# A change to a kernel

A Trainium2 kernel in raw Bass. Each change is traced through the code before it is run; then its result is given, and at the end why.

## The inputs

From the reference program:

~~~python
kernel_name = 'mk_adj_ffn_d2_adj_r2_1663c5'
~~~

The reference program's inputs, by name, type and shape:

~~~text
x: float32 [128, 64, 128]
adj: int32 [64, 64]
L0_gnn_w_qkv: float32 [128, 384]
L0_gnn_ln1_g: float32 [128]
L0_gnn_ln1_b: float32 [128]
L0_gnn_ln2_g: float32 [128]
L0_gnn_ln2_b: float32 [128]
L0_gnn_w1: float32 [128, 128]
L0_gnn_b1: float32 [128]
L0_gnn_w2: float32 [128, 128]
L0_gnn_b2: float32 [128]
L0_ffn_ln1_w: float32 [128]
L0_ffn_ln2_w: float32 [128]
L0_ffn_wq: float32 [128, 128]
L0_ffn_wk: float32 [64, 128]
L0_ffn_wv: float32 [64, 128]
L0_ffn_wo: float32 [128, 128]
L0_ffn_router_w: float32 [8, 128]
L0_ffn_w1: float32 [8, 341, 128]
L0_ffn_w2: float32 [8, 128, 341]
L0_ffn_w3: float32 [8, 341, 128]
L1_gnn_W1: float32 [128, 128]
L1_gnn_W2: float32 [128, 128]
L1_gnn_W3: float32 [128, 128]
L1_ffn_Wg: float32 [128, 8]
L1_ffn_bg: float32 [8]
L1_ffn_W1: float32 [8, 128, 512]
L1_ffn_b1: float32 [8, 512]
L1_ffn_W2: float32 [8, 512, 128]
L1_ffn_b2: float32 [8, 128]
~~~

## The kernel

This version passes the check below. Parts that the changes do not touch are left out, as marked.

~~~python
from collections import namedtuple
from contextlib import ExitStack
import concourse.bass as bass
from concourse import mybir
F32 = mybir.dt.float32
BF16 = mybir.dt.bfloat16
I32 = mybir.dt.int32
ALU = mybir.AluOpType
ACT = mybir.ActivationFunctionType
AX = mybir.AxisListType
FRAMES, NODES, C = 128, 64, 128
PAIRS = FRAMES // 2
PG = 4
GROUPS = PAIRS // PG
GT = PG * 128
PB = 2 * PG
EPS_LN = 1e-5
EPS_RMS = 1e-6
# ... lines 19 to 32 left out
ROW = C + 4
# ... lines 34 to 50 left out
        self.sem, self.per = sem, per
    def now(self, g, j=0):
        return self.sem, (g + 3) * self.per + (j + 1)
    def before(self, g, j=None, turns=1):
        return self.sem, (g + 3 - turns) * self.per + (self.per if j is None else j + 1)
def take_semaphore(ctx, nc, name):
    sem = ctx.enter_context(nc.semaphore(name))
# ... lines 58 to 74 left out
def turns(eng, first, last, body):
# ... lines 76 to 109 left out
def build(nc, A, out):
    TAKEN.clear()
    with ExitStack() as ctx:
        def sb(name, shape, dt=F32):
            return ctx.enter_context(nc.sbuf_tensor(name, shape, dt))
        x = sb("x", [128, PAIRS, C])
        ident = sb("ident", [128, 128])
# ... lines 117 to 141 left out
        psum = ctx.enter_context(nc.psum_tensor("psum", [128, 8, 512], F32))
# ... lines 143 to 180 left out
        vn = sb("vn", [128, PAIRS, C])
        T = Tables(ctx, nc)
        ahead = Ahead(ctx, nc, "ahead", max(A[n].shape[-1] for n in ("c_wall1", "c_wall2")))
        with ExitStack() as attention_ctx:
            sizes = dict(s=1024, pt=1024, v0=1088, v1=1088, y=GT, yT=GT, sq=GT, fT=GT)
            common = {n: attention_ctx.enter_context(nc.sbuf_tensor("common_" + n, [128, size], F32)) for n, size in sizes.items()}
# ... lines 187 to 195 left out
def norm_stats(dve, src, st, mv, ve, bn, agg, vs, g, eps, gate, waits=()):
    for w in waits:
        dve.wait_ge(*w)
    dve.sem_inc(gate.sem, 1)
    for p in range(PG):
        dve.bn_stats(st[:, p, :], src(p)).then_inc(bn.sem, 1)
    dve.wait_ge(*bn.now(g, PG - 1))
    dve.sem_inc(gate.sem, 1)
    for p in range(PG):
        dve.bn_aggr(mv[:, p, :], st[:, p, :]).then_inc(agg.sem, 1)
    dve.wait_ge(*agg.now(g, PG - 1))
    dve.tensor_scalar(ve[:, :], mv[:, :, 1], eps, None, ALU.add).then_inc(vs.sem, 1)
def phase_gnn0(nc, A, x, c, banks, behind, early, attention, common):
    ident, identb, half, maskb, adj, nobody = (c[n] for n in "ident identb half maskb adj nobody".split())
    with ExitStack() as ctx:
        def sb(name, shape, dt=F32):
            return ctx.enter_context(nc.sbuf_tensor("g0_" + name, shape, dt))
        def sig(name, per=1):
            return Signal(take_semaphore(ctx, nc, "g0_" + name), per)
# ... lines 215 to 226 left out
        off = [sb(f"off{i}", [128, PG]) for i in range(2)]
# ... lines 228 to 230 left out
        vs = [common[n][:, :].rearrange("m (f hp h2 d) -> m f hp h2 d", f=2 * PG, hp=4, h2=2) for n in ("v0", "v1")]
# ... lines 232 to 244 left out
        gate = sig("gate")
# ... lines 246 to 248 left out
        off_ready = sig("off_ready")
        mx_ready = sig("mx_ready", PG)
        s_ready = sig("s_ready", PG)
# ... lines 252 to 257 left out
        dve_signals = [bn0, ag0, ve0_ready, bn1, ag1, ve1_ready, bn2, ag2, ve2_ready, off_ready, mx_ready,
# ... lines 259 to 272 left out
        bT, bQ0, bQ1, bF, bS0, bS1, bPT, bO = banks
# ... lines 274 to 306 left out
        with nc.Block() as block:
# ... lines 308 to 317 left out
            def _(pe):
# ... lines 319 to 347 left out
                def head_v(i):
                    if not runs(i):
                        return
                    pe.wait_ge(*q_ready.now(i, 3))
                    wv = wqkv[:, 2 * C:3 * C].rearrange("c (hp h2 d) -> c hp h2 d", hp=4, h2=2)
                    for fr in range(2 * PG):
                        for h2 in range(2):
                            ins = pe.matmul(bQ0[64 * h2:64 * h2 + 64, 64 * fr:64 * fr + 64], xT[:, 64 * fr:64 * fr + 64],
                                            wv[:, :, h2, :], start=(fr == 0), stop=True, skip_group_check=True)
                    ins.then_inc(pe_v.sem, 1)
# ... lines 358 to 456 left out
            def _(act):
# ... lines 458 to 463 left out
                def head_xn(i):
# ... lines 465 to 469 left out
                    for p in range(PG):
                        act.activation(xn[i % 4][:, p, :], xp(i, p), ACT.Identity, bias=off[i % 2][:, p:p + 1],
                                       scale=rs0[i % 2][:, p:p + 1]).then_inc(xn_ready.sem, 1)
# ... lines 473 to 494 left out
                def head_v(i, b):
                    if not runs(i):
                        return
                    if i < 2:
                        act.wait_ge(v_zero, 3 * i + 3)
                    act.wait_ge(*pe_o.before(i, turns=2))
                    act.wait_ge(*pe_v.now(i))
                    bv = bQ0[:, :].rearrange("m (f hp d) -> m f hp d", f=2 * PG, hp=4)
                    for h2 in range(2):
                        r = slice(64 * h2, 64 * h2 + 64)
                        act.activation(vs[b][r, :, :, h2, 0:D0], bv[r, :, :, :], ACT.Copy).then_inc(v_ready.sem, 1)
# ... lines 506 to 555 left out
            def _(dve):
# ... lines 557 to 562 left out
                def head_off(i):
                    if not runs(i):
                        return
                    dve.wait_ge(*rs0_ready.now(i))
                    dve.wait_ge(*xn_ready.before(i, turns=2))
                    dve.scalar_tensor_tensor(out=off[i % 2][:, :], in0=mv0[:, :, 0], scalar=-1.0, in1=rs0[i % 2][:, :],
                                             op0=ALU.mult, op1=ALU.mult).then_inc(off_ready.sem, 1)
# ... lines 570 to 686 left out
            def _(pool):
# ... lines 688 to 732 left out
                def last_rs(i):
# ... lines 734 to 737 left out
                    pool.tensor_tensor(rs2[:, :], ve2[:, :], half[:, 0:PG], ALU.pow).then_inc(rs2_ready.sem, 1)
# ... lines 739 to 783 left out
class Routing:
    def __init__(self, ctx, nc, name, consts, state):
        def sb(n, shape, dt=F32):
            return ctx.enter_context(nc.sbuf_tensor(f"{name}_{n}", shape, dt))
        def sig(n, per=1):
            return Signal(take_semaphore(ctx, nc, f"{name}_{n}"), per)
# ... lines 790 to 795 left out
        self.both = sb("both", [128, PB, NE], BF16)
# ... lines 797 to 809 left out
        self.gate = sig("gate")
        self.landed = [take_semaphore(ctx, nc, f"{name}_landed{i}") for i in range(OUT)]
        self.dve_signals = [self.step, self.both_ready, self.d_ready, self.z_ready, self.pstep]
# ... lines 813 to 815 left out
    def tensor_logits(self, pe, bank, flatT, wr, g):
        half = g - BATCHES[batch_of(g)][0] // PG
        lo = NE * PG * half
# ... lines 819 to 835 left out
    def vector_choose(self, dve, t, bank, flat):
# ... lines 837 to 879 left out
        dve.wait_ge(*self.z_ready.before(t, turns=2))
        dve.wait_ge(*self.e_ready.before(t, turns=2))
        d = self.d[:, t % 2, 0:pairs, :]
        dve.tensor_tensor(d[:, :, NE], m[:, 1, :], m[:, 0, :], ALU.subtract).then_inc(self.d_ready.sem, 1)
        dve.tensor_tensor(d[:, :, 0:NE], lg, over_e(m[:, 0, :]), ALU.subtract).then_inc(self.d_ready.sem, 1)
    def scalar_exp(self, act, t, flat):
        d = self.d[:, t % 2, 0:BATCHES[t][1], :]
        act.wait_ge(*self.d_ready.now(t, 1))
        act.activation(flat[:, :, C], self.c["ids"][:, bass.ds(*BATCHES[t])], ACT.Copy).then_inc(self.e_ready.sem, 1)
        act.activation(flat[:, :, C + 2], d[:, :, NE], ACT.Exp).then_inc(self.e_ready.sem, 1)
        act.activation(d[:, :, 0:NE], d[:, :, 0:NE], ACT.Exp).then_inc(self.e_ready.sem, 1)
    def vector_z(self, dve, t, flat):
        dve.wait_ge(*self.e_ready.now(t, 2))
        dve.tensor_reduce(flat[:, :, C + 3], self.d[:, t % 2, 0:BATCHES[t][1], 0:NE], AX.X, ALU.add).then_inc(self.z_ready.sem, 1)
# ... lines 894 to 921 left out
    def pool_scatter(self, pool, t, first, last, flat, dest):
        pool.wait_ge(*self.pstep.now(t, 4))
        pool.wait_ge(*self.z_ready.now(t))
        pool.sem_inc(self.gate.sem, 1)
        for n in range(first, last):
# ... lines 927 to 930 left out
            pool.indirect_dma_start(out=dest, out_offset=bass.IndirectOffsetOnAxis(ap=self.pos[t % 2][:, k, p:p + 1], axis=0),
                                    in_=flat[:, p, :], in_offset=None).then_inc(self.landed[at % OUT], 16)
# ... lines 933 to 935 left out
class Tables:
# ... lines 937 to 939 left out
        def sb(n, shape, dt=F32):
            return ctx.enter_context(nc.sbuf_tensor("tab_" + n, shape, dt))
# ... lines 942 to 950 left out
        self.ei, self.off = sb("ei", [128, TILES]), sb("off", [128, TILES])
# ... lines 952 to 955 left out
    def vector(self, dve, c, base, counted):
# ... lines 957 to 960 left out
        ge, go, ei, off, rv, table = self.ge, self.go, self.ei, self.off, self.rv, self.table
# ... lines 962 to 993 left out
        for kind, lo, hi, ends in kinds:
            then(dve.tensor_tensor(ge[:, lo:hi, :], each_expert(iota[:, 0, lo:hi], hi - lo), each_tile(ends[:, :], hi - lo), ALU.is_ge))
        then(dve.tensor_reduce(ei[:, :], ge[:, :, :], AX.X, ALU.add))
        for kind, lo, hi, ends in kinds:
# ... lines 998 to 1004 left out
    def sync(self, sp, c, rows_in):
        nobody = c["nobody"]
        sp.wait_ge(self.chain, 1)
        for e in range(NE):
            row = sp.value_load(self.tail[0:1, e:e + 1], min_val=0, max_val=NE * CAP)
            sp.dma_start(rows_in[bass.ds(row, HALF), :], nobody[:, 2 * e, :]).then_inc(self.filled, 16)
        sp.wait_ge(self.filled, 16 * NE)
class SplitRouting:
    def __init__(self, ctx, nc, name, consts, base, bias):
        def sb(n, shape, dt=F32):
            return ctx.enter_context(nc.sbuf_tensor(f"{name}_{n}", shape, dt))
        def sig(n, per=1):
            return Signal(take_semaphore(ctx, nc, f"{name}_{n}"), per)
        self.c, self.base, self.bias = consts, base, bias
# ... lines 1019 to 1034 left out
        self.gate = sig("gate")
        self.landed = [take_semaphore(ctx, nc, f"{name}_landed{i}") for i in range(OUT)]
        self.dve_signals = [self.step, self.d_ready, self.pstep]
# ... lines 1038 to 1040 left out
    def tensor_logits(self, pe, bank, flatT, wr, g):
        half = g - BATCHES[batch_of(g)][0] // PG
        lo = NE * PG * half
# ... lines 1044 to 1060 left out
    def vector_choose(self, dve, t, bank):
# ... lines 1062 to 1097 left out
        dve.wait_ge(*self.e_ready.before(t, turns=2))
        dve.tensor_tensor(self.d[:, t % 2, 0:pairs], m[:, 1, :], m[:, 0, :], ALU.subtract).then_inc(self.d_ready.sem, 1)
    def scalar_exp(self, act, t, flat):
        act.wait_ge(*self.d_ready.now(t))
        act.activation(flat[:, :, C], self.c["ids"][:, bass.ds(*BATCHES[t])], ACT.Copy).then_inc(self.e_ready.sem, 1)
        act.activation(flat[:, :, C + 1], self.d[:, t % 2, 0:BATCHES[t][1]], ACT.Exp).then_inc(self.e_ready.sem, 1)
# ... lines 1104 to 1128 left out
    def pool_scatter(self, pool, t, first, last, flat, dest):
        pool.wait_ge(*self.pstep.now(t, 4))
        pool.wait_ge(*self.e_ready.now(t, 1))
        pool.sem_inc(self.gate.sem, 1)
        for n in range(first, last):
# ... lines 1134 to 1137 left out
            pool.indirect_dma_start(out=dest, out_offset=bass.IndirectOffsetOnAxis(ap=self.pos[t % 3][:, k, p:p + 1], axis=0),
                                    in_=flat[:, p, :], in_offset=None).then_inc(self.landed[at % OUT], 16)
# ... lines 1140 to 1142 left out
class SplitTables:
# ... lines 1144 to 1146 left out
        def sb(n, shape, dt=F32):
            return ctx.enter_context(nc.sbuf_tensor("stab_" + n, shape, dt))
# ... lines 1149 to 1158 left out
        self.ei, self.off = sb("ei", [128, 2, TILES_K]), sb("off", [128, 2, TILES_K])
# ... lines 1160 to 1162 left out
    def vector(self, dve, c, counted):
# ... lines 1164 to 1167 left out
        ge, go, ei, off, table = self.ge, self.go, self.ei, self.off, self.table
# ... lines 1169 to 1193 left out
        then(dve.tensor_tensor(own[:, :, 0:NE], first[:, :, 1:NE + 1], first[:, :, 0:NE], ALU.subtract))
        then(dve.tensor_tensor(left[:, :, :], th[:, :, :], own[:, :, 0:NE], ALU.subtract))
        summed(left, cumleft)
        then(dve.tensor_scalar(step[:, 0, :, :], tf[:, :, :], -2.0, float(HPE), ALU.mult, ALU.add))
        then(dve.scalar_tensor_tensor(out=step[:, 1, :, :], in0=own[:, :, 1:NE + 1], scalar=float(HPE), in1=th[:, :, :],
                                      op0=ALU.add, op1=ALU.subtract))
        for kind, lo, hi, ends in kinds:
            n_th = iota[:, 0, lo:hi]
            then(dve.tensor_tensor(ge[:, :, lo:hi, :], bass.AP(n_th.tensor, n_th.offset, [n_th.ap[0], [0, 2], [1, hi - lo], [0, NE]]),
                                   each_tile(ends[:, :, :], hi - lo), ALU.is_ge))
        then(dve.tensor_reduce(ei[:, :, :], ge[:, :, :, :], AX.X, ALU.add))
        for kind, lo, hi, ends in kinds:
            then(dve.tensor_tensor(go[:, :, lo:hi, :], ge[:, :, lo:hi, :], each_tile(step[:, kind, :, :], hi - lo), ALU.mult))
        then(dve.tensor_reduce(off[:, :, :], go[:, :, :, :], AX.X, ALU.add))
        for k in range(2):
            then(dve.tensor_scalar(off[:, k, FULL_K:TILES_K], off[:, k, FULL_K:TILES_K], own[:, k, 0:1], None, ALU.add))
        at, ex = [table[:, i, :].rearrange("t (k n) -> t k n", k=2) for i in range(2)]
        then(dve.tensor_tensor(at, off[:, :, :], iota[:, 1:3, :], ALU.add))
        then(dve.tensor_scalar(ex, ei[:, :, :], float(NE - 1), None, ALU.min))
    def sync(self, sp, c, rows_in):
        nobody = c["nobody"]
        sp.wait_ge(self.chain, 1)
        for k in range(2):
            for e in range(NE):
                row = sp.value_load(self.tail[0:1, k, e:e + 1], min_val=0, max_val=(LISTS - 1) * CAP)
                sp.dma_start(rows_in[bass.ds(row, HALF), :], nobody[:, 2 * e, 0:rows_in.shape[-1]]).then_inc(self.filled, 16)
        sp.wait_ge(self.filled, 16 * 2 * NE)
class Ahead:
# ... lines 1222 to 1226 left out
    def sync(self, sp, name, T, R, wall, rows_in):
        sp.wait_ge(T.chain, T.links)
        at = sp.value_load(T.table[0:1, 0, 0:1], min_val=0, max_val=T.lists * (CAP // HALF) - 2)
        if wall is not None:
            ex = sp.value_load(T.table[0:1, 1, 0:1], min_val=0, max_val=NE - 1)
            sp.dma_start(self.w[:, 0:wall.shape[-1]], wall[bass.ds(ex, 1), :, :].rearrange("a p n -> p (a n)")).then_inc(self.loaded[name], 16)
        for t in (LAST_BATCH - 1, LAST_BATCH):
            R.wait_landed(sp, t)
        sp.dma_start(self.xg[:, :, 0:rows_in.shape[-1]], rows_in.rearrange("(a p) c -> a p c", p=HALF)[bass.ds(at, 2), :, :].rearrange("a p c -> p a c"))\
# ... lines 1236 to 1238 left out
def attention_parts(ctx, nc, W, x, vn, psum, banks, c, T, state, dest, early, later, common, ahead, wall):
    ident, identb, half = c["ident"], c["identb"], c["half"]
    def sb(name, shape, dt=F32):
        return ctx.enter_context(nc.sbuf_tensor("a1_" + name, shape, dt))
    def sig(name, per=1):
        return Signal(take_semaphore(ctx, nc, "a1_" + name), per)
    FR = 2 * PG
    REP = H1 // KV1
    HQK = 2 * H1 + 2 * KV1
# ... lines 1248 to 1258 stand in the diff
    q = sb("q", [128, FR, REP, NODES])
    k = sb("k", [128, FR, KV1, NODES])
    vs = [sb(f"v{i}", [128, FR, KV1, D1 + 1]) for i in range(2)]
    s = common["s"][:, :].rearrange("n (u f k m) -> n u f k m", u=2, f=4, k=KV1)
# ... lines 1263 to 1267 left out
    sq = common["sq"][:, :].rearrange("n (p c) -> n p c", p=PG)
    flat = [common[n][:, 0:PB * ROW].rearrange("n (p c) -> n p c", p=PB) for n in ("v0", "v1")]
    fT = common["fT"]
    gate, act_gate = sig("gate"), sig("act_gate")
# ... lines 1272 to 1289 stand in the diff
    pool_signals = [root_ready]
    pe_hT, pe_p, pe_qk = sig("pe_hT"), sig("pe_p", 2), sig("pe_qk", 2)
    pe_s, pe_pt, pe_o = sig("pe_s", 2), sig("pe_pt", 2), sig("pe_o")
    pe_yT, pe_x, pe_fT = sig("pe_yT"), sig("pe_x"), sig("pe_fT")
    pe_signals = [pe_hT, pe_p, pe_qk, pe_s, pe_pt, pe_o, pe_yT, pe_x, pe_fT] + R.pe_signals
    bT, bP0, bP1, bR, bS0, bS1, bO0, bO1 = banks
    P_BANKS, S_BANKS, O_BANKS = [bP0, bP1], [bS0, bS1], [bO0, bO1]
    both_p = psum[:, 1:3, :]
    both_o = psum[:, 6:8, :]
    made = take_semaphore(ctx, nc, "a1_made")
# ... lines 1300 to 1314 stand in the diff
        dve.tensor_copy(c["tri"][:, :], c["tri32"][:, :]).then_inc(made, 1)
        dve.tensor_copy(causal[:, :], causal32[:, :]).then_inc(made, 1)
        dve.tensor_scalar(wqkv[:, :], wqkv[:, :], lnw[:, 0:1], None, ALU.mult).then_inc(made, 1)
        dve.tensor_scalar(state["base"][:, :], c["rev"][:, :], -float(CAP), float(NE * CAP), ALU.mult, ALU.add).then_inc(made, 1)
# ... lines 1319 to 1322 left out
    def open_dve(dve):
        open_signals(dve, dve_signals)
# ... lines 1325 to 1328 left out
    def xt(i, p):
        return x[:, bass.ds(i * PG + p, 1), :].rearrange("p a c -> p (a c)")
    def vt(i, p):
        return vn[:, bass.ds(i * PG + p, 1), :].rearrange("p a c -> p (a c)")
    def runs_root(g):
        return not isinstance(g, int) or runs(g + 2) or runs(g - 2)
    def tensor(pe, free_S, tail):
        def head_T(i):
            if not runs(i):
                return
            if i == 0:
                pe.wait_ge(*later)
                pe.wait_ge(made, 4)
                pe.wait_ge(setup, 9)
            if i > 3:
# ... lines 1344 to 1350 stand in the diff
                return
            pe.wait_ge(*q_ready.before(i))
            pe.wait_ge(*k_ready.before(i))
            pe.wait_ge(*hT_ready.now(i))
            for p in range(PG):
# ... lines 1356 to 1358 left out
                if p % 2:
                    ins.then_inc(pe_p.sem, 1)
        def turned_T(i):
# ... lines 1362 to 1364 left out
            pe.wait_ge(*r_ready.now(i, 3))
            for n in range(2):
                for p in range(PG):
                    ins = pe.transpose(P_BANKS[n][:, 128 * p:128 * p + 128], r[:, p, n, :], ident[:, :])
# ... lines 1369 to 1388 left out
        def probs_T(i, u):
            if not runs(i):
                return
            pe.wait_ge(*s_ready.now(i, u))
            for n in range(4):
                ins = pe.transpose(S_BANKS[u][:, 128 * n:128 * n + 128],
                                   s[:, u, n, :, :].rearrange("n k m -> n (k m)"), ident[:, :])
            ins.then_inc(pe_pt.sem, 1)
        def mix(i, b):
            if not runs(i):
                return
            pe.wait_ge(*x2_ready.before(i))
            pe.wait_ge(*y_ready.before(i))
            w = KV1 * (D1 + 1)
            for u in range(2):
                pe.wait_ge(*pt_ready.now(i, u))
                for p in range(2 * u, 2 * u + 2):
                    for n in range(REP):
                        for f in range(2):
                            ins = pe.matmul(O_BANKS[n][64 * f:64 * f + 64, w * p:w * p + w], pt[:, 2 * p + f, 64 * n:64 * n + 64],
                                            vs[b][:, 2 * p + f, :, :].rearrange("m k d -> m (k d)"),
                                            start=(p == 0), stop=True, skip_group_check=True)
            ins.then_inc(pe_o.sem, 1)
        def out_T(i):
# ... lines 1413 to 1416 left out
            else:
                pe.wait_ge(*fT_ready.before(i, turns=2))
            pe.wait_ge(*y_ready.now(i, 1))
            for p in range(PG):
                ins = pe.transpose(bT[:, 128 * p:128 * p + 128], y[:, p, :, :, :].rearrange("n r k d -> n (r k d)"),
                                   ident[:, :])
            ins.then_inc(pe_yT.sem, 1)
        def out_product(i):
# ... lines 1425 to 1427 left out
            for p in range(PG):
                ins = pe.matmul(bO0[:, 128 * p:128 * p + 128], yT[:, 128 * p:128 * p + 128], wo[:, :],
                                start=(p == 0), stop=True, skip_group_check=True)
            ins.then_inc(pe_x.sem, 1)
        def flat_T(i, b):
# ... lines 1433 to 1436 left out
            pe.wait_ge(*flat_ready.now(i, PG - 1))
            for p in range(PG):
                ins = pe.transpose(bT[:, 128 * p:128 * p + 128], flat[b // 2][:, PG * (b % 2) + p, 0:C], ident[:, :])
# ... lines 1440 to 1468 left out
        return step
    def scalar(act, tail):
        def head_T(i):
            if not runs(i):
# ... lines 1473 to 1486 stand in the diff
                    src = both_p[64 * f:64 * f + 64, :, 384 + D1 * kv:]
                    src = bass.AP(src.tensor, src.offset, [src.ap[0], src.ap[1], [2 * D1, 2], [1, D1]])
                    dst = vs[b][64 * kv:64 * kv + 64, :, kv, 0:D1]\
                        .rearrange("m (a p f) d -> m a p f d", a=2, p=2)[:, :, :, f, :]
                    act.activation(dst, src, ACT.Copy).then_inc(v_ready.sem, 1)
        def turned_T(i):
# ... lines 1493 to 1496 left out
            for n in range(REP):
                rows = slice(64 * n, 64 * n + 64)
                act.activation(q[rows, :, n, :], bP0[rows, :].rearrange("c (f n) -> c f n", f=FR), ACT.Copy)\
                   .then_inc(q_ready.sem, 1)
            act.wait_ge(*pe_qk.now(i, 1))
            for n in range(KV1):
                act.activation(k[:, :, n, :], bP1.rearrange("c (f n) -> c f n", f=FR), ACT.Copy,
                               scale=kvsel[:, n:n + 1]).then_inc(k_ready.sem, 1)
        def probs_T(i, u):
# ... lines 1506 to 1509 left out
            act.activation(pt[:, 4 * u:4 * u + 4, :].rearrange("m f n -> m (f n)"), S_BANKS[u][:, :], ACT.Exp, scale=float(D1) ** -0.5)\
               .then_inc(pt_ready.sem, 1)
        def out_T(i):
            if not runs(i):
                return
            act.wait_ge(*pe_yT.now(i))
            act.wait_ge(*pe_x.before(i))
            act.activation(yT[:, :], bT[:, :], ACT.Copy).then_inc(yT_ready.sem, 1)
# ... lines 1518 to 1532 stand in the diff
            for p in range(PG):
                act.activation(sq[:, p, :], vt(i, p), ACT.Square, accum_out=acc[:, p:p + 1]).then_inc(sq_ready.sem, 1)
        def out_flat(i, t, b):
            if not runs(i):
                return
            act.wait_ge(*root_ready.now(i + 4))
# ... lines 1539 to 1545 stand in the diff
            act.wait_ge(*pe_fT.now(i))
            act.wait_ge(*R.pe_logits.before(i))
            act.activation(fT[:, :], bT[:, :], ACT.Copy, scale=ln2w[:, 0:1]).then_inc(fT_ready.sem, 1)
        def step(g, b, h):
            head_T(g + 1)
            out_T(g - 1)
            t = batch_due(g, 4)
            if t is not None:
                R.scalar_exp(act, t, batch_rows(flat, t))
            if g == 0:
                tail(1)
# ... lines 1557 to 1568 stand in the diff
        return step
    def vector(dve, x_ready, tail):
# ... lines 1571 to 1589 stand in the diff
            src = P_BANKS[a][:, 0:HQK * D1].rearrange("t (h d) -> t h d", h=HQK)
            dve.wait_ge(*pe_p.now(i, a))
            if a == 0:
                dve.wait_ge(*r_ready.before(i))
            cs, sn = rope[:, 0, :], rope[:, 1, :]
            dve.tensor_tensor(t1[:, a, :, :], src, bass.AP(cs.tensor, cs.offset, [cs.ap[0], [0, HQK], [1, D1]]), ALU.mult)\
               .then_inc(turned.sem, 1)
            for n in range(2):
                lo, hi = slice(16 * n, 16 * n + 16), slice(16 - 16 * n, 32 - 16 * n)
                t = sn[:, lo]
                dve.tensor_tensor(t2[:, a, :, lo], src[:, :, hi],
                                  bass.AP(t.tensor, t.offset, [t.ap[0], [0, HQK], [1, 16]]), ALU.mult)\
                   .then_inc(turned.sem, 1)
        def rotated(i, a):
            if not runs(i):
                return
            dve.wait_ge(*turned.now(i, 3 * a + 2))
            if a == 0:
                dve.wait_ge(*pe_qk.before(i))
            for n in range(2):
# ... lines 1610 to 1612 left out
                dve.tensor_tensor(r[:, 2 * a:2 * a + 2, n, :].rearrange("t p (j d) -> t p j d", j=2), halves(t1), halves(t2),
                                  ALU.add).then_inc(r_ready.sem, 1)
        def soft(i, u):
# ... lines 1616 to 1620 left out
            dve.wait_ge(*s_ready.before(i, u))
            dve.tensor_reduce(m, sv, AX.X, ALU.max).then_inc(mx_ready.sem, 1)
            dve.wait_ge(*mx_ready.now(i, u))
            dve.wait_ge(*pe_pt.before(i, u))
            dve.tensor_tensor(s[:, u, :, :, :].rearrange("n f k m -> n (f k) m"), sv,
                              bass.AP(m.tensor, m.offset, [m.ap[0], [1, 4 * KV1], [0, NODES]]), ALU.subtract)\
               .then_inc(s_ready.sem, 1)
        def norm(i):
# ... lines 1629 to 1633 left out
            dve.reciprocal(rc[:, :, :], ov[:, :, :, D1]).then_inc(rc_ready.sem, 1)
# ... lines 1635 to 1638 left out
                dve.tensor_tensor(y[:, :, n, :, :], ov[:, n, :, 0:D1].rearrange("n (p k) d -> n p k d", k=KV1),
                                  bass.AP(m.tensor, m.offset, [m.ap[0], [KV1, PG], [1, KV1], [0, D1]]), ALU.mult)\
                   .then_inc(y_ready.sem, 1)
        def out_x2(i):
# ... lines 1643 to 1650 stand in the diff
            dve.wait_ge(*sq_ready.now(i, PG - 1))
            if not isinstance(i, int) or i > 0:
                dve.wait_ge(*root_ready.now(i + 3))
            dve.tensor_scalar(pin[:, 2, :], acc[:, :], 1.0 / C, EPS_RMS, ALU.mult, ALU.add).then_inc(ms_ready.sem, 1)
        def step(g, b, h):
# ... lines 1656 to 1660 left out
            soft(g, 1)
            if g == 0:
                tail(2)
            t = batch_due(g, 4)
# ... lines 1665 to 1671 stand in the diff
            rotated(g + 1, 1)
            out_x2(g - 1)
            t = batch_due(g, 3)
            if t is not None:
                R.vector_choose(dve, t, bR, batch_rows(flat, t))
# ... lines 1677 to 1683 left out
        return step
    def gpsimd(pool):
        def roots(g):
            if not runs_root(g):
# ... lines 1688 to 1700 stand in the diff
            if u is not None and BATCHES[u][1] == PB:
                R.pool_scatter(pool, u, 6, 16, batch_rows(flat, u), dest)
            if t is not None:
                R.pool_scatter(pool, t, 0, 6 if BATCHES[t][1] == PB else 2 * PG, batch_rows(flat, t), dest)
        return step
    def scalar_end(act):
        act.activation(ahead.probe[:, :], ident[:, 0:1], ACT.Silu)
# ... lines 1708 to 1716 left out
def phase_experts(nc, banks, c, T, state, rows_in, rows_out, wall, name, x, late, scale, ahead):
    chunks, HID = CH1, HID1
    NK = len(chunks)
    NW = wall.shape[-1]
    W2 = 2 * HID
    ident = c["ident"]
    with ExitStack() as ctx:
        def sb(n, shape, dt=F32):
            return ctx.enter_context(nc.sbuf_tensor(f"{name}_{n}", shape, dt))
        def sig(n, per=UN):
            return Signal(take_semaphore(ctx, nc, f"{name}_{n}"), per)
        def raw(n):
            return take_semaphore(ctx, nc, f"{name}_{n}")
# ... lines 1730 to 1744 left out
        h_ready = sig("h_ready", UN * NK)
# ... lines 1746 to 1748 left out
        gate, read_gate = raw("gate"), raw("read_gate")
        list_halves = rows_in.rearrange("(a p) c -> a p c", p=HALF)
        HPE = CAP // HALF
        bT, bY = banks[0], banks[7]
# ... lines 1753 to 1769 left out
        with nc.Block() as block:
            @block.sync
            def _(sp):
                def read(g, j):
# ... lines 1774 to 1779 left out
                    sp.dma_start(w[j][:, 0:NW], wall[bass.ds(ex, 1), :, :].rearrange("a p n -> p (a n)")).then_inc(loaded[j], 16)
                    n = halves(g, j)
                    sp.dma_start(xg[j][:, 0:n, :], list_halves[bass.ds(at, n), :, :].rearrange("a p c -> p a c")).then_inc(loaded[j], 16)
# ... lines 1783 to 1790 left out
            def _(pool):
                def body(g):
                    for j in range(tiles_in(g)):
                        pool.wait_ge(*y_ready.now(g, j))
                        pool.wait_ge(*dst_ready.now(g, 3 * j + 2))
                        pool.sem_inc(gate, 1)
# ... lines 1797 to 1806 left out
            def _(pe):
# ... lines 1808 to 1816 left out
                def up(g, j):
                    pe.wait_ge(*xT_ready.now(g, j))
                    pe.wait_ge(*h_ready.now(g, NK * (j - 2) + NK - 1))
# ... lines 1820 to 1826 left out
                def down(g, j):
                    jj = j % UN
                    pe.wait_ge(*h_ready.now(g, NK * j + NK - 1))
# ... lines 1830 to 1851 left out
            def _(act):
                open_signals(act, [xT_ready, act_done])
                def x_T(g, j):
# ... lines 1855 to 1857 left out
                    act.activation(xT[j % 2][:, 0:rows], bT[:, 0:rows], ACT.Copy, scale=scale[:, 0:1]).then_inc(xT_ready.sem, 1)
                def body(g, last=False):
                    n = tiles_in(g)
                    for j in range(n):
                        rows = HALF * halves(g, j)
                        for k, (c0, cn) in enumerate(chunks):
                            act.wait_ge(*pe_up.now(g, NK * j + k))
                            act.wait_ge(*h_ready.now(g, NK * (j - 2) + k))
# ... lines 1866 to 1874 left out
            def _(dve):
# ... lines 1876 to 1885 left out
                def late_add(g, j):
                    xt = x[:, bass.ds(g * UN + j, 1), :]
                    dve.tensor_tensor(xt, xt, late[:, bass.ds(g * UN + j, 1), :], ALU.add)
                def body(g, first=False, adds=True):
                    for j in range(tiles_in(g)):
# ... lines 1891 to 1893 left out
                        for k, (c0, cn) in enumerate(chunks):
                            dve.wait_ge(*act_done.now(g, NK * j + k))
                            dve.wait_ge(*pe_down.now(g, j - 2))
                            dve.tensor_tensor(hT[j % 2][0:cn, k, 0:rows], up_banks[j % 2][k][0:cn, TILE:TILE + rows],
                                              sg[j % 2][0:cn, k, 0:rows], ALU.mult).then_inc(h_ready.sem, 1)
# ... lines 1899 to 1914 left out
                def row_share(g, j):
# ... lines 1916 to 1919 left out
                    dve.tensor_scalar(out_, row[:, :, C + 1], rv[:, bass.ds(g * UN + j, 1)], None, ALU.is_equal).then_inc(sr.sem, 1)
# ... lines 1921 to 1925 left out
                    dve.reciprocal(sum_, sum_).then_inc(sr.sem, 1)
# ... lines 1927 to 1940 left out
class Combine:
    def __init__(self, ctx, nc, name, rows, depth=2):
# ... lines 1943 to 1947 left out
        self.gate = take_semaphore(ctx, nc, f"{name}_gate")
        self.dve_signals = [self.mixed]
    def fetch(self, eng, turn):
        for b in range(self.depth):
            g = turn * self.depth + b
            if not isinstance(turn, int) or turn > 0:
                eng.wait_ge(*self.mixed.before(g, turns=self.depth))
            eng.sem_inc(self.gate, 1)
            for k in range(2):
                eng.dma_start(self.ys[b][:, k, :, :], self.rows[:, k, bass.ds(g * PG, PG), :]).then_inc(self.landed[b], 16)
# ... lines 1958 to 1964 left out
def phase_gnn1(nc, W, x, banks, c, T, rows1, dest, ahead, wall, out_dram, resident, tile_w):
    ident, identb, half, adj = c["ident"], c["identb"], c["half"], c["adj"]
    with ExitStack() as ctx:
        def sb(name, shape, dt=F32):
            return ctx.enter_context(nc.sbuf_tensor("g1_" + name, shape, dt))
        def sig(name, per=1):
            return Signal(take_semaphore(ctx, nc, "g1_" + name), per)
        w1, w2, w3, wg, bg = (W[n] for n in "w1 w2 w3 wg bg".split())
        mask = sb("mask", [128, NODES], BF16)
        st = sb("st", [128, 2, PG, 6])
        mv0, mv1 = [sb(f"mv0{i}", [128, PG, 2]) for i in range(2)], sb("mv1", [128, PG, 2])
        ve, rs = sb("ve", [128, 2, PG]), sb("rs", [128, 2, PG])
# ... lines 1977 to 1987 left out
        flat = [sb(f"flat{i}", [128, PB, ROW2]) for i in range(3)]
        fT = sb("fT", [128, GT])
        setup = take_semaphore(ctx, nc, "g1_setup")
# ... lines 1991 to 1996 left out
        bn, part, vs = [sig("bn0", PG), sig("bn1", PG)], [sig("part0", PG), sig("part1", PG)], [sig("vs0"), sig("vs1")]
# ... lines 1998 to 2000 left out
        flat_ready = sig("flat_ready", PG)
        gate = sig("gate")
        dve_signals = bn + part + vs + [xn_ready, e_steps, rc_ready, x3_ready, flat_ready]\
# ... lines 2004 to 2011 left out
        bT, bH1, bH2, bH3, bE, bO0, bO1, bR = banks
        own, turned = bE[:, 0:256], bE[:, 256:512]
        with nc.Block() as block:
            @block.gpsimd
            def _(pool):
                pool.memset(h3[:, :, C:C + 1], 1.0).then_inc(setup, 1)
# ... lines 2018 to 2029 left out
        def xt(i, p):
            return x[:, bass.ds(i * PG + p, 1), :].rearrange("p a c -> p (a c)")
        with nc.Block() as block:
            @block.tensor
            def _(pe):
                def head_T(i):
                    if not runs(i):
                        return
                    pe.wait_ge(*fT_ready.before(i, turns=2))
# ... lines 2039 to 2091 left out
                def flat_T(i):
# ... lines 2093 to 2096 left out
                    pe.wait_ge(*flat_ready.now(i, PG - 1))
# ... lines 2098 to 2120 left out
            def _(act):
                def head_xT(i):
# ... lines 2123 to 2126 left out
                    act.activation(xT[:, :], bT[:, :], ACT.Copy).then_inc(xT_ready.sem, 1)
                def head(i):
                    if not runs(i):
                        return
                    for n, (bank, h) in enumerate([(bH1, h1), (bH2, h2)]):
                        act.wait_ge(*pe_h.now(i, n))
                        act.wait_ge(*pe_e.before(i))
                        act.activation(h[:, :], bank[:, :], ACT.Copy).then_inc(h12_ready.sem, 1)
                def head_h3(i):
# ... lines 2136 to 2139 left out
                    act.activation(h3[:, :, 0:C], bH3[:, :].rearrange("m (p c) -> m p c", p=PG), ACT.Copy).then_inc(h3_ready.sem, 1)
                def mixed_out(i):
                    if not runs(i):
                        return
                    for n, bank in enumerate([bO0, bO1]):
# ... lines 2145 to 2147 left out
                        for u in range(2):
                            act.activation(o[:, 2 * u + n, :], ov[:, u, 0:C], ACT.Relu, scale=rc[:, 2 * n + u:2 * n + u + 1]).then_inc(o_ready.sem, 1)
                def scores_own(i):
# ... lines 2151 to 2154 left out
                    act.activation(e0[:, :, :].rearrange("n p m -> n (p m)"), own, ACT.Copy, scale=0.2).then_inc(own_ready.sem, 1)
                def probs_T(i):
# ... lines 2157 to 2160 left out
                    act.activation(pt[:, :, :].rearrange("m q n -> m (q n)"), turned, ACT.Exp).then_inc(pt_ready.sem, 1)
                def flat_T(i):
# ... lines 2163 to 2166 left out
                    act.activation(fT[:, :], bT[:, :], ACT.Copy).then_inc(fT_ready.sem, 1)
# ... lines 2168 to 2181 left out
            def _(dve):
# ... lines 2183 to 2190 left out
                def head_xn(i):
# ... lines 2192 to 2195 left out
                    for p in range(PG):
                        dve.tensor_scalar(xn[:, p, :], xt(i, p), mv0[i % 2][:, p, 0:1], rs[:, 0, p:p + 1],
                                          ALU.subtract, ALU.mult).then_inc(xn_ready.sem, 1)
# ... lines 2199 to 2312 left out
def phase_last(nc, banks, c, T, rows_in, out_rows, resident, w, ahead):
    chunks, HID = CH2, HID2
    NK = len(chunks)
    NW = resident.shape[-1]
    ident = c["ident"]
    with ExitStack() as ctx:
        def sb(n, shape, dt=F32):
            return ctx.enter_context(nc.sbuf_tensor(f"m2_{n}", shape, dt))
        def sig(n, per=UN):
            return Signal(take_semaphore(ctx, nc, f"m2_{n}"), per)
        def raw(n):
            return take_semaphore(ctx, nc, f"m2_{n}")
# ... lines 2325 to 2335 left out
        xT_ready, h_ready = sig("xT_ready"), sig("h_ready", UN * NK)
        y_ready, yw_ready, w_ready = sig("y_ready"), sig("yw_ready"), sig("w_ready")
        share_ready = sig("share_ready", 4 * UN)
        gate, read_gate = raw("gate"), raw("read_gate")
        list_halves = rows_in.rearrange("(a p) c -> a p c", p=HALF)
        bT, bY = banks[0], banks[7]
# ... lines 2342 to 2369 left out
        with nc.Block() as block:
# ... lines 2371 to 2444 left out
            def _(act):
# ... lines 2446 to 2452 left out
                def body(g, k):
                    for j in range(UN):
                        rows = HALF * halves(g, j)
                        for n, (c0, cn) in enumerate(chunks):
# ... lines 2457 to 2460 left out
                            act.activation(hT[j % 2][0:cn, n, 0:rows], bank[0:cn, TILE * (n % 2):TILE * (n % 2) + rows], ACT.Gelu,
                                           bias=w[j][:, b1:b1 + 1]).then_inc(h_ready.sem, 1)
# ... lines 2463 to 2577 left out
~~~

## The check

Each version is built for the chip and then run in the instruction-level simulator with its race detector on. The run must end, and the outputs must be finite and agree with the reference within bounds. A version can fail by a data race, a semaphore race, a deadlock, NaN or inf, wrong values, a read of memory that it has not written, or a refusal by the build. The simulator fills memory that was never written with NaN and refuses most reads of bytes that still belong to an earlier tile. The race detector takes semaphore waits and drains, with what follows from them, as order. Queue order serves between TensorE's matmuls and transposes, except in the row-tile case below; on another engine it does not order a compute instruction's write after an earlier compute instruction's read, whatever the distance. It also counts as data races, when nothing orders them, two engines on one PSUM bank and 32-partition quadrant, reads included; two matmuls from different row tiles of one tiling mode into one bank and quadrant; and two Pool instructions in which different Q7 cores both read or both write the same 16 partitions, the cores being counted from each operand's start partition. A wait on an engine's compute instruction covers its earlier compute instructions. Most reads of SBUF or PSUM bytes last written under another tensor's name are refused, padding included.

## Change 1, to the kernel above

~~~diff
--- before.py
+++ after.py
@@ -1248,11 +1248,12 @@
     wqkv, kvsel, wo, wr, lnw, ln2w, rope, causal32 = (W[n] for n in "wqkv kvsel wo wr lnw ln2w rope causal32".split())
     causal = sb("causal", [128, NODES], BF16)
     st, mv = sb("st", [128, PG, 6]), sb("mv", [128, PG, 2])
-    pin, root = sb("pin", [128, 3, PG]), sb("root", [128, 3, PG])
-    inv = sb("inv", [128, PG])
+    ve, inv = sb("ve", [128, PG]), sb("inv", [128, PG])
+    pin, roots_of = sb("pin", [128, 3, PG]), [sb(f"root{i}", [128, 3, PG]) for i in range(4)]
+    off = [sb(f"off{i}", [128, PG]) for i in range(2)]
     acc = sb("acc", [128, PG])
     cube = sb("cube", [128, 3, PG])
-    h = sb("h", [128, PG, C])
+    hs = [sb(f"h{i}", [128, PG, C]) for i in range(3)]
     hT = sb("hT", [128, GT])
     t1, t2 = [sb(n, [128, 2, HQK, D1]) for n in ("t1", "t2")]
     r = sb("r", [128, PG, 2, 128])
@@ -1272,18 +1273,18 @@
     setup = take_semaphore(ctx, nc, "a1_setup")
     R = Routing(ctx, nc, "a1r", c, state)
     T.signals(ctx, nc, "a1t")
-    bn, part, vs_ready, inv_ready, in_ready = sig("bn", PG), sig("part", PG), sig("vs"), sig("inv"), sig("in")
-    vn_ready = sig("vn_ready", PG)
+    bn, part, vs_ready, inv_ready, in_ready = sig("bn", PG), sig("part", PG), sig("vs"), sig("inv"), sig("in", 2)
+    off_ready = sig("off_ready")
     turned, r_ready = sig("turned", 6), sig("r_ready", 4)
     mx_ready, s_ready = sig("mx_ready", 2), sig("s_ready", 2)
     rc_ready, y_ready = sig("rc_ready"), sig("y_ready", 2)
-    x2_ready, ms_ready = sig("x2_ready"), sig("ms_ready")
-    dve_signals = [bn, part, vs_ready, inv_ready, in_ready, vn_ready, turned, r_ready, mx_ready, s_ready,
+    x2_ready, ms_ready = sig("x2_ready", PG), sig("ms_ready")
+    dve_signals = [bn, part, vs_ready, inv_ready, in_ready, off_ready, turned, r_ready, mx_ready, s_ready,
                    rc_ready, y_ready, x2_ready, ms_ready] + R.dve_signals
     hT_ready, v_ready, pt_ready = sig("hT_ready"), sig("v_ready", 4), sig("pt_ready", 2)
     q_ready, k_ready = sig("q_ready", 2), sig("k_ready", 2)
     yT_ready, fT_ready = sig("yT_ready"), sig("fT_ready")
-    h_ready, sq_ready, flat_ready = sig("h_ready", PG), sig("sq_ready", PG), sig("flat_ready", PG)
+    h_ready, sq_ready, flat_ready = [sig(n, PG) for n in ("h_ready", "sq_ready", "flat_ready")]
     act_signals = [hT_ready, v_ready, pt_ready, q_ready, k_ready, yT_ready, fT_ready,
                    h_ready, sq_ready, flat_ready] + R.act_signals
     root_ready = sig("root_ready")
@@ -1300,15 +1301,16 @@
     def prepare_pool(pool):
         pool.wait_ge(early["const"], 16 * 6)
         pool.memset(c["ones"][:, :], 1.0).then_inc(setup, 1)
-        pool.memset(cube[:, :, :], -0.5).then_inc(setup, 1)
+        pool.memset(cube[:, 0, :], 0.5).then_inc(setup, 1)
+        pool.memset(cube[:, 1:3, :], -0.5).then_inc(setup, 1)
         pool.memset(q[:, :, :, :], 0.0).then_inc(setup, 1)
         for i in range(2):
             pool.memset(vs[i][:, :, :, :], 0.0).then_inc(setup, 1)
-        pool.wait_ge(setup, 5)
+        pool.wait_ge(setup, 6)
         for kv in range(KV1):
             for i in range(2):
                 pool.memset(vs[i][64 * kv:64 * kv + 64, :, kv, D1:D1 + 1], 1.0).then_inc(setup, 1)
-        pool.wait_ge(setup, 9)
+        pool.wait_ge(setup, 10)
     def prepare_dve(dve):
         dve.wait_ge(*later)
         dve.wait_ge(early["const"], 16 * 6)
@@ -1344,7 +1346,7 @@
                 pe.wait_ge(*fT_ready.before(i, turns=4))
             pe.wait_ge(*h_ready.now(i, PG - 1))
             for p in range(PG):
-                ins = pe.transpose(bT[:, 128 * p:128 * p + 128], h[:, p, :], ident[:, :])
+                ins = pe.transpose(bT[:, 128 * p:128 * p + 128], hs[i % 3][:, p, :], ident[:, :])
             ins.then_inc(pe_hT.sem, 1)
         def project(i):
             if not runs(i):
@@ -1473,14 +1475,14 @@
                 return
             if i == 0:
                 act.wait_ge(*later)
-                act.wait_ge(setup, 9)
+                act.wait_ge(setup, 10)
             act.wait_ge(*pe_hT.now(i))
             act.wait_ge(*pe_p.before(i))
             act.activation(hT[:, :], bT[:, :], ACT.Copy).then_inc(hT_ready.sem, 1)
         def head_v(i, b):
             if not runs(i):
                 return
-            act.wait_ge(*turned.now(i, 5))
+            act.wait_ge(*pe_p.now(i, 1))
             act.wait_ge(*pe_o.before(i, turns=2))
             for f in range(2):
                 for kv in range(KV1):
@@ -1518,15 +1520,16 @@
         def head_h(i):
             if not runs(i):
                 return
-            act.wait_ge(*root_ready.now(i))
-            act.wait_ge(*vn_ready.now(i, PG - 1))
-            act.wait_ge(*pe_hT.before(i))
+            act.wait_ge(*off_ready.now(i))
+            act.wait_ge(*pe_hT.before(i, turns=3))
+            act.wait_ge(*x2_ready.before(i, turns=3))
             for p in range(PG):
-                act.activation(h[:, p, :], vt(i, p), ACT.Copy, scale=root[:, 1, p:p + 1]).then_inc(h_ready.sem, 1)
+                act.activation(hs[i % 3][:, p, :], xt(i, p), ACT.Identity, bias=off[i % 2][:, p:p + 1],
+                               scale=roots_of[i % 4][:, 1, p:p + 1]).then_inc(h_ready.sem, 1)
         def out_squares(i):
             if not runs(i):
                 return
-            act.wait_ge(*x2_ready.now(i))
+            act.wait_ge(*x2_ready.now(i, PG - 1))
             act.wait_ge(*ms_ready.before(i))
             act.wait_ge(*sq_ready.before(i))
             act.sem_inc(act_gate.sem, 1)
@@ -1539,7 +1542,7 @@
             R.wait_block(act, i // 2 - 2)
             act.sem_inc(act_gate.sem, 1)
             for p in range(PG):
-                act.activation(flat[b // 2][:, PG * (b % 2) + p, 0:C], vt(i, p), ACT.Copy, scale=root[:, 2, p:p + 1]).then_inc(flat_ready.sem, 1)
+                act.activation(flat[b // 2][:, PG * (b % 2) + p, 0:C], vt(i, p), ACT.Copy, scale=roots_of[i % 4][:, 2, p:p + 1]).then_inc(flat_ready.sem, 1)
         def flat_T(i):
             if not runs(i):
                 return
@@ -1557,12 +1560,12 @@
             out_flat(g - 2, h - 1, (b - 2) % 4)
             if g == 0:
                 tail(2)
+            head_v(g + 1, 1 - b % 2)
             flat_T(g - 2)
             probs_T(g, 0)
             probs_T(g, 1)
             if g == -1:
                 tail(0)
-            head_v(g + 1, 1 - b % 2)
             turned_T(g + 1)
             head_h(g + 2)
             out_squares(g - 1)
@@ -1571,19 +1574,20 @@
         def head_stats(i):
             if not runs(i):
                 return
-            norm_stats(dve, lambda p: xt(i, p), st, mv, pin[:, 0, :], bn, part, vs_ready, i, EPS_LN, gate,
+            norm_stats(dve, lambda p: xt(i, p), st, mv, ve, bn, part, vs_ready, i, EPS_LN, gate,
                        [root_ready.before(i), x_ready.now(i, 2)])
             dve.wait_ge(*vs_ready.now(i))
-            dve.reciprocal(inv[:, :], pin[:, 0, :]).then_inc(inv_ready.sem, 1)
+            dve.reciprocal(inv[:, :], ve[:, :]).then_inc(inv_ready.sem, 1)
+            dve.tensor_scalar(pin[:, 1, :], ve[:, :], 1.0 + EPS_RMS, -EPS_LN, ALU.mult, ALU.add).then_inc(in_ready.sem, 1)
             dve.wait_ge(*inv_ready.now(i))
-            dve.tensor_scalar(pin[:, 1, :], inv[:, :], -EPS_LN, 1.0 + EPS_RMS, ALU.mult, ALU.add).then_inc(in_ready.sem, 1)
-        def head_vn(i):
+            dve.tensor_scalar(pin[:, 0, :], inv[:, :], -EPS_LN, 1.0 + EPS_RMS, ALU.mult, ALU.add).then_inc(in_ready.sem, 1)
+        def head_off(i):
             if not runs(i):
                 return
             dve.wait_ge(*root_ready.now(i))
-            for p in range(PG):
-                dve.tensor_scalar(vt(i, p), xt(i, p), mv[:, p, 0:1], root[:, 0, p:p + 1],
-                                  ALU.subtract, ALU.mult).then_inc(vn_ready.sem, 1)
+            dve.wait_ge(*h_ready.before(i, turns=2))
+            dve.scalar_tensor_tensor(out=off[i % 2][:, :], in0=mv[:, :, 0], scalar=-1.0,
+                                     in1=roots_of[i % 4][:, 1, :], op0=ALU.mult, op1=ALU.mult).then_inc(off_ready.sem, 1)
         def rotate(i, a):
             if not runs(i):
                 return
@@ -1643,8 +1647,11 @@
             if not runs(i):
                 return
             dve.wait_ge(*pe_x.now(i))
-            vg = vn[:, bass.ds(i * PG, PG), :]
-            dve.tensor_tensor(vg, bO0.rearrange("n (p c) -> n p c", p=PG), vg, ALU.add).then_inc(x2_ready.sem, 1)
+            dve.wait_ge(*h_ready.now(i, PG - 1))
+            dve.wait_ge(*root_ready.now(i))
+            for p in range(PG):
+                dve.scalar_tensor_tensor(out=vt(i, p), in0=hs[i % 3][:, p, :], scalar=roots_of[i % 4][:, 0, p:p + 1],
+                                         in1=bO0[:, C * p:C * p + C], op0=ALU.mult, op1=ALU.add).then_inc(x2_ready.sem, 1)
         def out_ms(i):
             if not runs(i):
                 return
@@ -1665,7 +1672,7 @@
             if t is not None:
                 R.vector_rows(dve, t, bR)
                 R.vector_z(dve, t, batch_rows(flat, t))
-            head_vn(g + 2)
+            head_off(g + 2)
             rotate(g + 1, 0)
             rotate(g + 1, 1)
             rotated(g + 1, 0)
@@ -1688,13 +1695,14 @@
                 return
             lo, hi = (0 if runs(g + 2) else 2), (3 if runs(g - 2) else 2)
             if runs(g + 2):
-                pool.wait_ge(*in_ready.now(g + 2))
-                pool.wait_ge(*vn_ready.before(g + 2))
-                pool.wait_ge(*h_ready.before(g + 2))
+                pool.wait_ge(*in_ready.now(g + 2, 1))
+                pool.wait_ge(*h_ready.before(g + 2, turns=4))
+                pool.wait_ge(*off_ready.before(g + 2, turns=4))
+                pool.wait_ge(*x2_ready.before(g + 2, turns=4))
             if runs(g - 2):
                 pool.wait_ge(*ms_ready.now(g - 2))
-                pool.wait_ge(*flat_ready.before(g - 2))
-            pool.tensor_tensor(root[:, lo:hi, :], pin[:, lo:hi, :], cube[:, lo:hi, :], ALU.pow).then_inc(root_ready.sem, 1)
+                pool.wait_ge(*flat_ready.before(g - 2, turns=4))
+            pool.tensor_tensor(roots_of[(g + 2) % 4][:, lo:hi, :], pin[:, lo:hi, :], cube[:, lo:hi, :], ALU.pow).then_inc(root_ready.sem, 1)
         def step(g, b, h):
             roots(g)
             t, u = batch_due(g, 4), batch_due(g, 5)
~~~

### Trace

1. The hunks in order.
- Buffers: new `ve`, four `roots_of`, two `off`, three `hs` in place of `root` and `h`.
- Signals: `in` per 2, `off_ready` replaces `vn_ready`, `x2_ready` per PG.
- `prepare_pool`: `cube` is set by two memsets, so `setup` counts 6 and then 10.
- PE `head_T` transposes `hs[i % 3]` into `bT`.
- ACT `head_T` waits `setup, 10`. ACT `head_v` waits `pe_p.now(i, 1)` instead of `turned.now(i, 5)`; it reads `both_p = psum[:, 1:3, :]`.
- `head_h` reads `xt`, `off[i % 2]`, `roots_of[i % 4][:, 1]`, writes `hs[i % 3]`. `out_squares` waits `x2_ready.now(i, PG - 1)`.
- `out_flat` scales with `roots_of[i % 4][:, 2]`.
- ACT `step`: `head_v(g + 1)` moves ahead of `flat_T(g - 2)` and `probs_T(g, u)`.
- DVE `head_stats` writes `ve`, `inv`, `pin[:, 1]`, `pin[:, 0]`; `head_off` replaces `head_vn`.
- `out_x2` writes `vt` from `hs`, `roots_of[:, 0]` and `bO0`.
- DVE `step` calls `head_off(g + 2)`.
- Pool `roots` has new waits and writes `roots_of[(g + 2) % 4]`.

2. Arithmetic. Let ve = var + EPS_LN. Before, vn = (x − mean)·ve^−0.5 and h = vn·(1 + EPS_RMS − EPS_LN/ve)^−0.5, so h = (x − mean)·(ve(1 + EPS_RMS) − EPS_LN)^−0.5. After, `pin[:, 1]` = ve(1 + EPS_RMS) − EPS_LN with exponent −0.5, and h = x·root1 + off with off = −mean·root1: the same h. `pin[:, 0]` = 1 + EPS_RMS − EPS_LN/ve with exponent 0.5, and h·root0 = (x − mean)·ve^−0.5 = vn. `out_x2` adds `bO0` to that, with one PSUM input only. The values agree.

3. `setup`. Pool increments: ones 1, cube 2, q 1, vs 2, giving 6; with KV1 = 2 (`k_ready` per 2) four more give 10. Pool and ACT wait for 10. PE `head_T` still holds `pe.wait_ge(setup, 9)`. That line lies in the unchanged part, and 9 is now one short of the total. Increments 7 to 10 come from four memsets with no wait between them. The Trainium skill, GPSIMD Engine Reference, says consecutive Pool instructions are not a barrier between cores. Whether PE starts after `pool.wait_ge(setup, 10)` depends on the block structure, which is left out. For the data: PE reads `q` and `vs` only after ACT's `q_ready` and `v_ready`, and ACT's `head_T(0)` waits for 10 before `head_v(0)` and `turned_T(0)`.

4. `roots_of` slots. `roots(g)` writes slot (g + 2) % 4: rows 0 and 1 for group g + 2, row 2 for group g − 2, and (g − 2) % 4 = (g + 2) % 4. `out_flat(i)` waits `root_ready.now(i + 4)`, which is `roots(i + 2)`, writer of slot (i + 4) % 4 = i % 4. For i = 5, `roots(7)` writes slot 1, and `out_flat(5)` reads slot 1. Overwrite: `roots(4)` writes slot 2, last read by `head_h(2)`, `head_off(2)` and `out_x2(2)`; `before(6, turns=4)` is the last increment of group 2 on `h_ready`, `off_ready` and `x2_ready`. Row 2 of slot 2 was read by `out_flat(-2)`, which does not run; for g = 8, `flat_ready.before(6, turns=4)` covers `out_flat(2)` on slot 2. Each reader is covered. `out_x2(g - 2)` runs in DVE step g − 1, and `roots(g)` also waits `ms_ready.now(g - 2)`, which follows `out_x2(g - 2)` through `sq_ready`, so no new cycle forms.

5. `hs` and `off`. `head_h(5)` writes `hs[2]`, last read by PE `head_T(2)` and `out_x2(2)`; `pe_hT.before(5, turns=3)` and `x2_ready.before(5, turns=3)` name group 2. `head_h(g + 2)` thus waits for `out_x2(g - 1)` in DVE step g, which needs `pe_x(g - 1)` and so ACT `out_T(g - 1)`, earlier in ACT step g. `head_off(5)` writes `off[1]` after `h_ready.before(5, turns=2)`, group 3. `head_h` reaches `roots_of` through `off_ready`, which follows `root_ready.now(i)`. These close.

6. `ve`, `inv`, `pin`. `ve` is written by `norm_stats` and read by both `reciprocal` and the `pin[:, 1]` line after `vs_ready.now(i)`. The next write waits `root_ready.before(i)`, which follows `in_ready.now(i - 1, 1)` on Pool; that wait covers the earlier DVE reads. `mv` read by `head_off(i)` and rewritten by `bn_aggr(i + 1)`: the wait on `bn.now` is on a later DVE instruction and covers it, given the order in DVE `step`, part of which is left out.

7. `head_v` against `rotate`. `P_BANKS = [bP0, bP1]`, and from the order of `banks` these are taken as banks 1 and 2, matching `both_p = psum[:, 1:3, :]`. ACT reads `both_p[64 * f:64 * f + 64, :, 384 + D1 * kv:]`: both banks, partitions 0–63 for f = 0 and 64–127 for f = 1, all four quadrants. DVE `rotate(i, a)` reads `P_BANKS[a][:, 0:HQK * D1]` on all 128 partitions, three instructions per a, after `pe_p.now(i, a)`. The Trainium skill, PSUM — Partial Sum Buffer, states that two engines on one bank and quadrant collide even read against read and at disjoint columns; the check counts the same. Before the change `turned.now(i, 5)` was the sixth increment, the last `rotate(i, 1)` read, and put ACT after DVE. Is there another order now?

8. ACT after DVE? For i = 0 (ACT step −1): `head_T(0)` waits `later`, `setup`, `pe_hT(0)`, `pe_p.before(0)`; `out_T`, `out_flat`, `flat_T`, `probs_T` do not run for negative groups. `head_v(0)` waits `pe_p.now(0, 1)` = 3·2 + 2 = 8 and `pe_o.before(0, turns=2)`, an opening value. `pe_p(0)` comes from `project(0)`, which precedes `rotate(0, ·)`. None of these follows `turned`.

9. DVE after ACT? `rotate(0, 0)` waits `pe_p.now(0, 0)` = 7 and `r_ready.before(0)`; `rotate(0, 1)` waits `pe_p` 8, the very increment that frees `head_v(0)`. Before them in DVE step −1 stands `head_off(1)`, waiting `root_ready.now(1)` and `h_ready.before(1, turns=2)`, an opening value. `roots(-1)` waits only on DVE's `in_ready` and opening values. No line waits on `v_ready` on DVE. So ACT's reads of banks 1 and 2 and DVE's `rotate(0, 1)` read of bank 2 start from one increment with no order between them. Middle trip, i = 8: `head_off(9)` waits `h_ready` of group 7, issued in ACT step 5, well before `head_v(8)` in step 7. Last trip, i = 15: `head_off(16)` does not run. The pair is unordered in every group.

10. Remaining: PE `turned_T(i)` writes `P_BANKS` after `r_ready.now(i, 3)`; any wait there on `v_ready` is in lines left out. SBUF grows by two `hs` of 2 KiB each plus small tiles; the total cannot be formed.

11. Weighing. The numbers and the new slot waits hold. The stale `setup, 9` wait is one short of the total. The bank conflict between ACT `head_v(0)` and DVE `rotate(0, a)` on banks 1 and 2 lacks an ordering on every schedule and arises in the first group. The forecast is a data race on PSUM.

Verdict before the run: it fails with a data race (chance of passing: 4 in 100).

### Result

The version failed with a data race.

~~~text
PsumBankConflict: PSUM bank conflict (core 0): Activation READ(psum) and the earlier DVE READ(psum) both use PSUM bank 1, partitions 0-31, and nothing orders them: the earlier instruction is DVE instruction #857 and engine Activation is only synchronized with DVE instructions through #847.
Prior Instruction I-7356 : DVE TensorTensor out=[dt.float32@a1_t2_set+16:[[768, 128], [32, 12], [1, 16]]] in=[dt.float32@psum_set+512:[[4096, 128], [32, 12], [1, 16]], dt.float32@W_rope_set+48:[[64, 128], [0, 12], [1, 16]]] op=AluOpType.mult  update:S[a1_turned]++1
Current Instruction I-4756 : ACT Activation wait:S[a1_pe_o]>=2 out=[dt.float32@a1_v0_set:[[528, 64], [132, 4], [1, 32]]] in=[dt.float32@psum_set+896:[[4096, 64], [512, 2], [64, 2], [1, 32]], 0, 1, 0] func=ActivationFunctionType.Copy  update:S[a1_v_ready]++1
~~~

## Trying a fix

Steps 7 to 9 found it: `I-4756` is `head_v(0)` (`a1_pe_o` at 2), `I-7356` the `rotate(0, 0)` read, both on bank 1. `rotate` must follow `v_ready`, which keeps the early `head_v`. Step 3's stale `setup, 9` is mended too.

~~~diff
--- before.py
+++ after.py
@@ -1342,5 +1342,5 @@
                 pe.wait_ge(*later)
                 pe.wait_ge(made, 4)
-                pe.wait_ge(setup, 9)
+                pe.wait_ge(setup, 10)
             if i > 3:
                 pe.wait_ge(*fT_ready.before(i, turns=4))
@@ -1596,4 +1596,5 @@
             if a == 0:
                 dve.wait_ge(*r_ready.before(i))
+                dve.wait_ge(*v_ready.now(i, 3))
             cs, sn = rope[:, 0, :], rope[:, 1, :]
             dve.tensor_tensor(t1[:, a, :, :], src, bass.AP(cs.tensor, cs.offset, [cs.ap[0], [0, HQK], [1, D1]]), ALU.mult)\
~~~

All four `head_v` reads now end before the first `rotate` read of either bank, and `rotate(i, 1)` follows in the DVE queue. The message puts `head_v(0)` behind DVE only through #847, before `rotate`, so group 0 has no cycle. The risk is a deadlock in a later step: PE's unprinted order must give `pe_p` before it waits for the ACT work now behind `head_v`. Pool reaches 10 on `setup`, so that wait ends. Chance of passing: 76 in 100.

The patched version passed the check.

The run confirms that the added `v_ready.now(i, 3)` wait closes the conflict without a deadlock; the patched version was not run on a chip. It cures the fault and keeps the early `head_v`, but gives up starting `rotate` before those copies end. Restoring `turned.now(i, 5)` in `head_v` is another place. The `setup, 10` hunk was not tested alone, and no run showed `setup, 9` to be a fault.

## Why change 1 failed

The deciding rule is the check's and agrees with the Trainium skill, PSUM — Partial Sum Buffer: two engines on one bank and quadrant collide, reads and disjoint columns included. By that page, overlapping reads on a chip raise `PSUM_COLLISION` and mostly return wrong data (not run here). Before the change, the wait on `turned` in `head_v` protected these copies, since it followed the last `rotate` read; `pe_p` proves only that `project` wrote the banks.

The trace in hindsight. Step 7 decided it: the dropped `turned.now(i, 5)` had been the order between `rotate` and `head_v`; steps 8 and 9 found no substitute. The message settles step 7's assumption that `bP0` is bank 1. It names `rotate(i, 0)` on bank 1, where step 9 singled out `rotate(0, 1)` on bank 2; step 11 covered both. As to the `setup, 9` wait of step 3, the failing run stopped at another fault, and the patched version waits for 10. Steps 3, 6 and 10 rested on left-out lines; steps 8 and 9 took unprinted opening values, and step 9's "No line waits on `v_ready` on DVE" covered printed lines only. The message shows the pair for group 0 alone; step 9's "in every group" was not shown by the run.

To carry over. When a PSUM reader's wait is moved from another engine's semaphore to the matmul's, list every other engine that reads or writes the same bank and quadrant, and find a wait that still orders the two accesses, in either direction, even at disjoint columns.
